# A change to a kernel

A Trainium2 kernel in raw Bass. Each change is traced through the code before it is run; then its result is given, and at the end why.

## The inputs

From the reference program:

~~~python
kernel_name = 'mk_early_fusion_d4_tok_img1024_r4_9e746f'
~~~

The reference program's inputs, by name, type and shape:

~~~text
x: float32 [16, 3, 96, 96]
txt: float32 [16, 77, 256]
L0_tok_W1: float32 [768, 256]
L0_tok_b1: float32 [256]
L0_tok_W2: float32 [256, 256]
L0_tok_b2: float32 [256]
L0_attn_W_dt: float32 [256, 256]
L0_attn_b_dt: float32 [256]
L0_attn_W_B: float32 [16, 256]
L0_attn_W_C: float32 [16, 256]
L0_attn_D_param: float32 [256]
L0_attn_A_log: float32 [256, 16]
L0_attn_gamma: float32 [256]
L0_attn_beta: float32 [256]
L0_ffn_gate_w: float32 [15, 256]
L0_ffn_fc1_w: float32 [15, 512, 256]
L0_ffn_fc1_b: float32 [15, 512]
L0_ffn_geglu_mult: float32 [15, 256]
L0_ffn_fc2_w: float32 [15, 256, 256]
L0_ffn_fc2_b: float32 [15, 256]
L0_ffn_s_fc1_w: float32 [1024, 256]
L0_ffn_s_fc1_b: float32 [1024]
L0_ffn_s_geglu_mult: float32 [512]
L0_ffn_s_fc2_w: float32 [256, 512]
L0_ffn_s_fc2_b: float32 [256]
L1_attn_W_f: float32 [768, 256]
L1_attn_b_f: float32 [768]
L1_attn_W_down: float32 [256, 384]
L1_ffn_W_fc: float32 [1024, 256]
L1_ffn_ln_w: float32 [1024]
L1_ffn_ln_b: float32 [1024]
L1_ffn_W_proj: float32 [256, 1024]
L2_attn_W_theta: float32 [64, 256]
L2_attn_W_phi: float32 [64, 256]
L2_attn_W_g: float32 [256, 256]
L2_ffn_w_gate: float32 [1024, 256]
L2_ffn_w_up: float32 [1024, 256]
L2_ffn_w_down: float32 [256, 1024]
L3_attn_params: float32 [16, 136]
L3_attn_Wv: float32 [256, 256]
L3_attn_bv: float32 [256]
L3_attn_Wo: float32 [256, 256]
L3_attn_bo: float32 [256]
L3_ffn_w_router: float32 [256, 8]
L3_ffn_w1: float32 [8, 256, 1024]
L3_ffn_b1: float32 [8, 1024]
L3_ffn_w2: float32 [8, 1024, 256]
L3_ffn_b2: float32 [8, 256]
~~~

## The kernel

This version passes the check below. Parts that the changes do not touch are left out, as marked.

~~~python
import numpy as np
import concourse.bass as bass
from concourse import mybir
from contextlib import ExitStack
F32 = mybir.dt.float32
F16 = mybir.dt.float16
I32 = mybir.dt.int32
U32 = mybir.dt.uint32
ALU = mybir.AluOpType
ACT = mybir.ActivationFunctionType
AX = mybir.AxisListType
NB = 16
L = 113
LP = 36
D = 256
KC = D // 128
GB = 4
NG = NB // GB
GT = GB * L
T = NB * L
WS = 64.0
ROWS = ((0, 112), (112, 1))
EPS = 1e-5
def wait_alone(eng, core, sem, value):
    if not isinstance(value, int):
        value = eng.to_reg(value)
    eng.wait_ge(core.gate, 1)
    eng.wait_ge(sem, value)
# ... lines 29 to 31 left out
    def step(self, ins):
        ins.then_inc(self.sem, 1)
        self.n += 1
        self.eng.wait_ge(self.sem, self.base + self.n)
# ... lines 36 to 41 left out
    def sb(self, name, shape, dt=F32):
        return self.ctx.enter_context(self.nc.sbuf_tensor(f"{self.name}_{name}", shape, dt))
# ... lines 44 to 59 left out
def split_weights(st, core, loads, again=()):
# ... lines 61 to 84 left out
    def sb(self, name, shape, dt=F32):
        return self.ctx.enter_context(self.nc.sbuf_tensor(name, shape, dt, side="right"))
# ... lines 87 to 97 left out
    def high(self, act, n):
        act.wait_ge(self.landed[n], 16)
        act.activation(self.loads[n][2], self.buf[n][:], ACT.Copy, scale=WS).then_inc(self.hi_done, 1)
    def low(self, dve, n):
        dve.wait_ge(self.hi_done, n + 1)
        dve.scalar_tensor_tensor(self.loads[n][3], self.buf[n][:], WS, self.loads[n][2], ALU.mult, ALU.subtract)
# ... lines 104 to 129 left out
        dram, out, scale = self.mats[i]
# ... lines 131 to 151 left out
class SharedWeights:
    FC = 4
    def __init__(self, early):
        FC = self.FC
        self.s1_hi, self.s1_lo = (early.sb(f"shared_{n}", [128, KC, 2 * FC * 128], F16) for n in ("s1_hi", "s1_lo"))
        self.s2_hi, self.s2_lo = (early.sb(f"shared_{n}", [128, FC, D], F16) for n in ("s2_hi", "s2_lo"))
        self.b1 = early.sb("shared_b1", [128, 2 * FC])
        self.b2_hi, self.b2_lo = early.sb("shared_b2_hi", [1, D], F16), early.sb("shared_b2_lo", [1, D], F16)
class GruWeights:
    EC = 3
    def __init__(self, early):
        EC = self.EC
# ... lines 164 to 166 left out
class GeluWeights:
    FC, HF = 8, 1024
# ... lines 169 to 177 left out
class GluWeights:
    FC, HF = 8, 1024
# ... lines 180 to 329 left out
def mm3(pe, out, w_hi, w_lo, x_hi, x_lo, start, stop):
    pe.matmul(out, w_hi, x_hi, start=start, stop=False)
    pe.matmul(out, w_hi, x_lo, start=False, stop=False)
    return pe.matmul(out, w_lo, x_hi, start=False, stop=stop)
# ... lines 334 to 349 left out
def stage_tokens(nc, core, d, m):
    PC = 6
# ... lines 352 to 355 left out
        w1_hi, w1_lo = st.sb("w1_hi", [128, PC, D], F16), st.sb("w1_lo", [128, PC, D], F16)
        w2_hi, w2_lo = st.sb("w2_hi", [128, KC, D], F16), st.sb("w2_lo", [128, KC, D], F16)
        b2_hi, b2_lo = st.sb("b2_hi", [1, D], F16), st.sb("b2_lo", [1, D], F16)
        b1 = st.sb("b1", [128, KC])
# ... lines 360 to 413 left out
                def step(at):
                    copy_tokens(at)
                    mw.low(dve, at)
# ... lines 417 to 472 left out
def stage_features(nc, core, name, src, affine=None, full=None, rows=None):
    with Stage(nc, name) as st:
# ... lines 475 to 484 left out
        with nc.Block() as block:
# ... lines 486 to 522 left out
            def _(act):
                for i in range(NG // 2):
                    for u in range(2):
                        for c in range(KC):
                            cols = bass.ds(i * (2 * GT) + u * GT, GT)
                            act.wait_ge(tp_ready, i * 4 + (u * KC + c + 1))
                            if affine is not None:
                                act.activation(core.xt_hi[:, c, cols], tp[u][c][:, 0:GT], ACT.Identity,
                                               bias=affine[1][:, c:c + 1],
                                               scale=affine[0][:, c:c + 1]).then_inc(hi_done, 1)
# ... lines 533 to 603 left out
def need(eng, sem, value):
    if not isinstance(value, int) or value > 0:
        eng.wait_ge(sem, value)
NS = 16
def stage_ssm_inputs(nc, core, d, ssm):
    with Stage(nc, "ssmin") as st:
# ... lines 610 to 613 left out
        row, low = st.sb("row", [128, 1], I32), st.sb("low", [128, 1])
# ... lines 615 to 627 left out
        with nc.Block() as block:
# ... lines 629 to 655 left out
            def _(act):
# ... lines 657 to 663 left out
                for i in range(NG):
                    for c in range(KC):
                        act.wait_ge(pd_ready, i * 2 + (c + 1))
                        act.activation(az[c][:], pd[c][:, 0:GT], ACT.Abs, bias=b_dt[:, c:c + 1],
                                       scale=1.0 / WS).then_inc(pd_abs, 1)
# ... lines 669 to 707 left out
def stage_ssm_scan(nc, core, ssm):
    R = 4
    UN = KC * NS
    with Stage(nc, "scan") as st:
# ... lines 712 to 714 left out
        pb, py = ([st.ps(f"{n}{j}", [128, 512]) for j in range(2)] for n in ("pb", "py"))
# ... lines 716 to 723 left out
        with nc.Block() as block:
# ... lines 725 to 744 left out
            def _(pe):
# ... lines 746 to 762 left out
                def turn(q, c):
                    pe.wait_ge(y_out, q * KC + (c + 1))
                    need(pe, added, q * KC + c)
                    for j in range(GB):
                        last = pe.transpose(pt[0:L, j, :], yt[c][:, j * L:(j + 1) * L], core.ident[:])
                    last.then_inc(turned, 1)
# ... lines 769 to 784 left out
            def _(act):
                act.wait_ge(zeroed, KC)
                def copy_out(q):
                    for c in range(KC):
                        act.wait_ge(summed, q * UN + (UN - KC + c + 1))
                        need(act, turned, q * KC)
                        act.activation(yt[c][:], py[c][:, 0:GT], ACT.Copy).then_inc(y_out, 1)
                def body(q, behind):
                    cols = bass.ds(q * GT, GT)
                    for n in range(NS):
                        act.wait_ge(c_ready, q * NS + (n + 1))
                        need(act, weighed, q * UN + KC * (n - 1))
                        act.activation(ct[n % 2][:], pc[:, 0:GT], ACT.Copy).then_inc(c_copied, 1)
                        for c in range(KC):
                            u = n * KC + c
                            need(act, scanned, q * UN + (u + 1 - KC))
                            act.activation(abar[c][:, 0:GT].rearrange("p (b t) -> p b t", t=L)[:, :, 1:L],
                                           ssm.dt[:, c, cols].rearrange("p (b t) -> p b t", t=L)[:, :, 1:L],
                                           ACT.Exp, scale=ssm.a[:, c * NS + n:c * NS + n + 1]).then_inc(decay, 1)
# ... lines 804 to 808 left out
            def _(dve):
                for c in range(KC):
                    dve.memset(abar[c][:, 0:GT].rearrange("p (b t) -> p b t", t=L)[:, :, 0:1], 0.0).then_inc(zeroed, 1)
                def add_y(q, c):
                    dve.wait_ge(turned, q * KC + (c + 1))
# ... lines 814 to 838 left out
class At:
    def __init__(self, i, c, n=4):
        self.i, self.c, self.n, self.j = i, c, n, i * n + c
    def of(self, depth):
        return self.c % depth, self.i * (self.n // depth) + self.c // depth
    def __add__(self, k):
        return At(self.i, self.c + k, self.n)
def steps(eng, n, body):
    for c in range(n % 4):
        body(At(0, c))
    with eng.Fori(0, n // 4) as i:
        for c in range(4):
            body(At(i, n % 4 + c))
PACK = 6
class Moe:
    def __init__(self, name, experts, picks, in_chunks, hid_chunks, gelu, mult, norm):
        self.name, self.E, self.K, self.NF, self.FH = name, experts, picks, in_chunks, hid_chunks
        self.gelu, self.mult, self.norm = gelu, mult, norm
        self.blocks = (picks * T + 127 * experts) // 128
        self.blocks += 1 - self.blocks % 2
        self.words = -(-self.blocks // PACK)
        self.halves = 2 if KC * in_chunks * 128 > 1024 else 1
        self.steps = experts * self.halves
    def buffers(self, nc, ctx, weights):
        def sb(name, shape, dt, ctx=ctx):
            return ctx.enter_context(nc.sbuf_tensor(f"{self.name}_{name}", shape, dt))
        self.b1 = sb("b1", [128, self.E, self.NF], F32)
        self.router_hi, self.router_lo = (sb(n, [128, KC * self.E], F16) for n in ("router_hi", "router_lo"))
        self.b2_hi, self.b2_lo = (sb(n, [self.E, D], F16) for n in ("b2_hi", "b2_lo"))
        self.weight, self.slot = sb("weight", [L, NB, self.K], F32), sb("slot", [128, NB, self.K], U32)
        self.ids, self.expert = sb("ids", [128, self.blocks], U32), sb("expert", [1, self.blocks], I32)
        self.packed = sb("packed", [1, self.words], I32)
        self.w1_hi, self.w1_lo = (sb(n, [128, self.E, KC, self.NF * 128], F16, weights) for n in ("w1_hi", "w1_lo"))
# ... lines 872 to 877 stand in the diff
        self.n1 = KC * m.NF * 128
        self.buf = [st.sb(f"wbuf{p}", [128, (self.n1 + m.FH * D) // m.halves]) for p in range(depth)]
        self.landed, self.hi_done, self.lo_done = ([st.sem(f"w_{n}{p}") for p in range(depth)]
                                                   for n in ("landed", "hi", "lo"))
        self.small, self.ready = st.sem("small_landed"), st.sem("mult_ready")
        self.w1h, self.w1l, self.w2h, self.w2l = (w[:].rearrange("p e k n -> p e (k n)")
                                                  for w in (m.w1_hi, m.w1_lo, m.w2_hi, m.w2_lo))
        if m.mult:
            self.gain = st.sb("gain", [128, m.E, m.FH])
        self.router, self.b2 = st.sb("router", [128, KC * m.E]), st.sb("b2", [m.E, D])
    def parts(self, at, w1, w2):
        m, n1, buf = self.m, self.n1, self.buf[at.of(self.depth)[0]]
        if m.halves == 2:
            half, expert = at.of(2)
            return [((w1, w2)[half][:, bass.ds(expert, 1), :], buf[:], None)]
        e = bass.ds(at.j, 1)
        return [(w1[:, e, :], buf[:, 0:n1], None)] + [
            (w2[:, e, f * D:(f + 1) * D], buf[:, n1 + f * D:n1 + (f + 1) * D],
             self.gain[:, e, f:f + 1].rearrange("p a b -> p (a b)")) for f in range(m.FH)]
    def load_small(self, sp):
# ... lines 898 to 900 left out
        sp.dma_start(m.b1[:], d[m.name + "b1"]).then_inc(self.small, 16)
        sp.dma_start(self.router[:], d[m.name + "router"]).then_inc(self.small, 16)
        sp.dma_start(self.b2[:], d[m.name + "b2"]).then_inc(self.small, 16)
    def load(self, sp, at):
        b, uses = at.of(self.depth)
        sp.wait_ge(self.lo_done[b], uses)
        sp.dma_start(self.buf[b][:].rearrange("p (a n) -> p a n", a=1),
                     self.d[self.m.name + "w"][:, bass.ds(at.j, 1), :]).then_inc(self.landed[b], 16)
    def high(self, act, at):
        b, uses = at.of(self.depth)
        act.wait_ge(self.landed[b], uses * 16 + 16)
        for dst, src, g in self.parts(at, self.w1h, self.w2h):
            ins = act.activation(dst, src.rearrange("p (a n) -> p a n", a=1), ACT.Copy if g is None
                                 else ACT.Identity, scale=WS if g is None else g)
        ins.then_inc(self.hi_done[b], 1)
    def scale_small(self, dve):
# ... lines 917 to 922 left out
        else:
            dve.tensor_scalar(m.b1[:], m.b1[:], WS, None, ALU.mult).then_inc(self.ready, 2)
# ... lines 925 to 928 left out
        dve.scalar_tensor_tensor(m.b2_lo[:], self.b2[:], WS, m.b2_hi[:], ALU.mult,
                                 ALU.subtract).then_inc(self.ready, 1)
        dve.wait_ge(self.ready, 5)
    def low(self, dve, at):
        b, uses = at.of(self.depth)
        dve.wait_ge(self.hi_done[b], uses + 1)
        for (dst, src, g), (hi, _, _) in zip(self.parts(at, self.w1l, self.w2l),
                                             self.parts(at, self.w1h, self.w2h)):
            ins = dve.scalar_tensor_tensor(dst, src.rearrange("p (a n) -> p a n", a=1),
                                           WS if g is None else g, hi, ALU.mult, ALU.subtract)
        ins.then_inc(self.lo_done[b], 1)
def stage_route(nc, core, m, d):
    E, K, N = m.E, m.K, m.blocks
    with Stage(nc, m.name + "r") as st:
# ... lines 943 to 968 left out
        (log_ready, log_out, shifted, exped, masks, hot_ready, counts, blocks_hot, blocks_numbered, lanes_hot, ids_ready,
         comb_done, turned, comb_high, comb_split) = (st.sem(n) for n in (
# ... lines 971 to 980 left out
        with nc.Block() as block:
            @block.gpsimd
            def _(pool):
# ... lines 984 to 1000 left out
                for q in range(NG):
                    pool.wait_ge(blocks_hot, q + 1)
                    g = slice(q * GB, (q + 1) * GB)
                    pool.tensor_tensor(by_seq[:, g, :], by_seq[:, g, :], token[:, g].unsqueeze(2)
                                       .to_broadcast([L, GB, K * N]), ALU.mult).then_inc(blocks_numbered, 1)
            @block.tensor
            def _(pe):
# ... lines 1008 to 1020 left out
                for q in range(NG):
# ... lines 1022 to 1026 left out
                    last.then_inc(turned, 1)
# ... lines 1028 to 1044 left out
            def _(act):
                act.preload_act_table(ACT.Exp)
                act.wait_ge(log_ready, 1)
                act.activation(logit[:], plog[:], ACT.Copy, scale=1.0 / WS).then_inc(log_out, 1)
                act.wait_ge(shifted, 1)
                act.activation(prob[:], part[:], ACT.Exp).then_inc(exped, 1)
                for q in range(NG):
                    act.wait_ge(turned, q + 1)
                    act.activation(comb_hi[:, q * GT:(q + 1) * GT], pcomb[q % 2][:, 0:GT],
                                   ACT.Copy).then_inc(comb_high, 1)
            @block.vector
            def _(dve):
# ... lines 1057 to 1061 left out
                dve.tensor_tensor(part[:], logit[:], over_e(top[:]), ALU.subtract).then_inc(shifted, 1)
# ... lines 1063 to 1066 left out
                for b in range(NB):
                    ins = dve.max(vals[:, b, :], prob[:, b, :])
                ch.step(ins)
                for b in range(NB):
                    ins = dve.max_index(idx[:, b, :], vals[:, b, :], prob[:, b, :])
                ch.step(ins)
                ch.step(dve.tensor_copy(idxf[:], idx[:]))
                for k in range(K):
                    ins = dve.tensor_tensor(hot[k][:], iota_e[:].unsqueeze(1).to_broadcast([L, NB, E]),
# ... lines 1076 to 1096 left out
                def split_comb(q):
                    dve.wait_ge(comb_high, q + 1)
                    dve.tensor_tensor(comb_lo[:, q * GT:(q + 1) * GT], pcomb[q % 2][:, 0:GT],
                                      comb_hi[:, q * GT:(q + 1) * GT], ALU.subtract).then_inc(comb_split, 1)
# ... lines 1101 to 1131 left out
                for q in range(NG):
                    add_bias(q * 2)
                    hot_rows(dve, lane_hot, iota_p, lane, q).then_inc(lanes_hot, 1)
                    add_bias(q * 2 + 1)
                ch.step(dve.tensor_tensor(past[:], bend[0:1, :].unsqueeze(1).to_broadcast([1, N, E]),
                                          iota_n[0:1, :].unsqueeze(2).to_broadcast([1, N, E]), ALU.is_le))
                dve.wait_ge(places, 1 + PACK)
                numbers = owner[:].rearrange("p w c -> p (w c)")[:, 0:N]
                ch.step(dve.tensor_reduce(out=numbers, in_=past[:], op=ALU.add, axis=AX.X))
                ch.step(dve.tensor_scalar(owner[:], owner[:], E - 1.0, None, ALU.min))
                dve.tensor_copy(m.expert[:], numbers)
                ch.step(dve.tensor_tensor(place[:], place[:], owner[:], ALU.mult))
                ch.step(dve.tensor_reduce(out=word[:], in_=place[:], op=ALU.add, axis=AX.X))
                ch.step(dve.tensor_copy(m.packed[:], word[:]))
                dve.wait_ge(ids_ready, 1)
                ch.step(dve.tensor_copy(m.ids[:], pids[:]))
# ... lines 1148 to 1161 stand in the diff
        py = [st.ps(f"py{p}", [128, 512]) for p in two]
        idx_ready, gathered, turned = ([st.sem(f"{n}{p}") for p in four] for n in ("idx_ready", "gathered", "turned"))
        xb_ready, h_ready, b1_ready, gate_ready, a_ready, hi_ready, lo_ready, y_ready, y_out, stored = (
# ... lines 1165 to 1170 stand in the diff
            @block.gpsimd
            def _(pool):
                if prepare is not None:
                    prepare.on_pool(pool)
                def gather(at):
                    p, before = at.of(4)
                    wait_alone(pool, core, turned[p], before)
                    pool.tensor_copy(idx[p][:], m.ids[:, bass.ds(at.j, 1)]).then_inc(idx_ready[p], 1)
                    wait_alone(pool, core, idx_ready[p], before + 1)
                    pool.indirect_dma_start(xg[p][:], None, m.rows[:, :],
                                            bass.IndirectOffsetOnAxis(ap=idx[p][:, 0:1], axis=0)
                                            ).then_inc(gathered[p], 16)
# ... lines 1183 to 1189 stand in the diff
                    bias(at)
                for n in range(3):
                    gather(At(0, n))
                steps(pool, N - 3, step)
                for n in range(N - 3, N):
                    bias(At(0, n))
            @block.tensor
            def _(pe):
                words = nc.values_load_multi_w_load_instructions(
                    m.packed[0:1, 0:m.words], engines=[mybir.EngineType.PE], min_val=0, max_val=16 ** PACK - 1)[1]
                def expert(n):
# ... lines 1201 to 1323 stand in the diff
                    p, before = at.of(2)
                    sp.wait_ge(y_out[p], before + 1)
                    sp.dma_start(m.out[bass.ds(at.j * 128, 128), :], yo[p][:]).then_inc(stored[p], 16)
                if prepare is not None:
                    prepare.on_sync(sp)
                steps(sp, N, store)
                if prepare is not None:
                    prepare.at_end(sp)
                sp.wait_ge(stored[0], 16 * ((N + 1) // 2))
                sp.wait_ge(stored[1], 16 * (N // 2))
class Combine:
    def __init__(self, st, m):
        self.m = m
        self.got = [[st.sb(f"got{j}{k}", [128, D]) for k in range(m.K)] for j in range(GB)]
        self.gathered = [st.sem(f"gathered{j}") for j in range(GB)]
        self.added, self.picks_added = st.sem("added"), st.sem("picks_added")
    def gather(self, pool, core):
        m = self.m
        for b in range(NB):
# ... lines 1343 to 1345 left out
            for k in range(m.K):
                pool.indirect_dma_start(self.got[j][k][:], None, m.out[:, :],
                                        bass.IndirectOffsetOnAxis(ap=m.slot[:, b, k:k + 1], axis=0)
                                        ).then_inc(self.gathered[j], 16)
    def add(self, dve, core, q, j):
        m = self.m
        dve.wait_ge(self.gathered[j], (q + 1) * (16 * m.K))
        b = bass.ds(q * GB + j, 1)
        for k in range(m.K):
            ins = dve.scalar_tensor_tensor(core.h[:, b, :], self.got[j][k][0:L, :].unsqueeze(1),
                                           m.weight[:, b, k:k + 1].rearrange("p a b -> p (a b)"), core.h[:, b, :],
                                           ALU.mult, ALU.add)
            if k < m.K - 1:
                ins.then_inc(self.picks_added, 1)
                dve.wait_ge(self.picks_added, (q * GB + j) * (m.K - 1) + (k + 1))
        ins.then_inc(self.added, 1)
def stage_combine(nc, core, m, out):
    with Stage(nc, m.name + "c") as st:
        combine = Combine(st, m)
        stored = st.sem("stored")
        rows = out.rearrange("b t d -> t b d")
        with nc.Block() as block:
            @block.sync
            def _(sp):
                for q in range(NG):
                    sp.wait_ge(combine.added, (q + 1) * GB)
                    for r, n in ROWS:
                        sp.dma_start(rows[r:r + n, q * GB:(q + 1) * GB, :],
                                     core.h[r:r + n, q * GB:(q + 1) * GB, :]).then_inc(stored, 16)
                sp.wait_ge(stored, 16 * len(ROWS) * NG)
# ... lines 1376 to 1382 left out
def stage_shared(nc, core, d, m, w, middle):
    FC = w.FC
    with Stage(nc, "shared") as st:
        s1_hi, s1_lo, s2_hi, s2_lo, b1, b2_hi, b2_lo = w.s1_hi, w.s1_lo, w.s2_hi, w.s2_lo, w.b1, w.b2_hi, w.b2_lo
        middle = middle(st)
        two, R = range(2), 3
        gate, a32 = ([st.sb(f"{n}{r}", [128, GT]) for r in range(R)] for n in ("gate", "a32"))
        a_hi, a_lo = ([st.sb(f"{n}{p}", [128, FC, GT], F16) for p in two] for n in ("a_hi", "a_lo"))
# ... lines 1391 to 1393 left out
        x_ready, g_ready, gated, a_ready, hi_ready, lo_ready = (st.sem(n) for n in (
# ... lines 1395 to 1397 left out
        with nc.Block() as block:
# ... lines 1399 to 1405 left out
            def _(pe):
                def features(q):
                    cols = slice(q * GT, (q + 1) * GT)
                    for f in range(FC):
                        n = q * FC + f
                        if n >= R:
                            pe.wait_ge(a_ready, n - R + 1)
# ... lines 1413 to 1418 left out
                def outputs(q):
                    pe.wait_ge(lo_ready, q * FC + FC)
# ... lines 1421 to 1437 left out
            def _(act):
                def high(q, f):
                    n = q * FC + f
                    act.wait_ge(a_ready, n + 1)
                    if f == 0 and q >= 2:
                        act.wait_ge(o_ready[0], (q - 1) * 2)
                        act.wait_ge(o_ready[1], (q - 1) * 2)
                    act.activation(a_hi[q % 2][:, f, :], a32[n % R][:], ACT.Copy).then_inc(hi_ready, 1)
                for q in range(NG):
                    for f in range(FC):
# ... lines 1448 to 1451 left out
                        act.activation(gate[n % R][:], pg[n % R][:, 0:GT], ACT.Gelu, bias=b1[:, FC + f:FC + f + 1],
                                       scale=1.0 / WS).then_inc(gated, 1)
# ... lines 1454 to 1458 left out
            def _(dve):
                def low(q, f):
                    n = q * FC + f
                    dve.wait_ge(hi_ready, n + 1)
                    dve.tensor_tensor(a_lo[q % 2][:, f, :], a32[n % R][:], a_hi[q % 2][:, f, :],
                                      ALU.subtract).then_inc(lo_ready, 1)
                    combine.add(dve, core, q, f)
# ... lines 1466 to 1488 left out
def stage_gru(nc, core, d, w, late):
    EC = w.EC
    LS = L + 1
    with Stage(nc, "gru") as st:
        wf_hi, wf_lo, wd_hi, wd_lo, bf, nbf = w.wf_hi, w.wf_lo, w.wd_hi, w.wd_lo, w.bf, w.nbf
        late = late(st)
        two = range(2)
# ... lines 1496 to 1501 left out
        k_ready, x_ready, sig_ready, sum_ready, drive_ready, scanned, hi_ready, lo_ready = (
# ... lines 1503 to 1505 left out
        N = NG * EC
        unit = lambda n: divmod(n, EC)
        groups = lambda t: t.rearrange("p (b t) -> p b t", t=L)
        with nc.Block() as block:
# ... lines 1510 to 1545 left out
            def _(act):
                act.wait_ge(edges, 4)
                def gates(n):
# ... lines 1549 to 1551 left out
                    act.activation(keep[p][:, :, 1:LS], groups(pk[p][:, 0:GT]), ACT.Sigmoid, bias=nbf[:, e:e + 1],
                                   scale=-1.0 / WS)
                    act.activation(zg[p][:], pk[p][:, 0:GT], ACT.Sigmoid, bias=bf[:, e:e + 1], scale=1.0 / WS)
                    act.wait_ge(x_ready, n + 1)
                    act.activation(sx[p][:], px[p][:, 0:GT], ACT.Sigmoid, bias=bf[:, EC + e:EC + e + 1],
                                   scale=1.0 / WS)
                    act.activation(rx[p][:], px[p][:, 0:GT], ACT.Relu, bias=bf[:, EC + e:EC + e + 1],
                                   scale=1.0 / WS).then_inc(sig_ready, 1)
# ... lines 1560 to 1613 left out
def stage_bit_gelu(nc, core, d, w):
    FC, HF = 8, 1024
    wq, wp, lnw, lnb = w.wq, w.wp, w.lnw, w.lnb
    with Stage(nc, "bgm") as st:
        two = range(2)
# ... lines 1619 to 1623 left out
        a_hi, a_lo = ([st.sb(f"{n}{p}", [128, FC, GT], F16) for p in two] for n in ("a_hi", "a_lo"))
        ph = [st.ps(f"ph{p}", [L, HF]) for p in two]
# ... lines 1626 to 1628 left out
        h_ready, gelu_done, stats, aggr, normed = (st.sem(n) for n in (
            "h_ready", "gelu_done", "stats", "aggr", "normed"))
        eps_added = st.sem("eps_added")
        t_ready, hi_ready, full_ready, lo_ready = (st.sem(n) for n in (
# ... lines 1633 to 1645 left out
        with nc.Block() as block:
# ... lines 1647 to 1654 left out
            def _(pe):
                def hidden(q, u, j):
                    p = j % 2
                    need(pe, gelu_done, q * GB + (j - 1))
                    tok = bass.ds(q * GT + j * L, L)
                    for s in range(2):
                        n = 0
                        for k in range(KC):
                            for x in (core.xt_hi, core.xt_lo):
                                last = pe.matmul(ph[p][:, s * 512:(s + 1) * 512], x[:, k, tok],
                                                 wq[:, k, s * 512:(s + 1) * 512], start=n == 0, stop=n == 3)
                                n += 1
                    last.then_inc(h_ready, 1)
# ... lines 1668 to 1688 left out
                def hidden(q, u, j):
                    p = j % 2
                    act.wait_ge(h_ready, q * GB + (j + 1))
                    need(act, normed, q * GB + (j - 1))
                    act.activation(g[p][:], ph[p][:], ACT.Gelu).then_inc(gelu_done, 1)
# ... lines 1694 to 1706 left out
                def hidden(q, u, j):
                    p, n = j % 2, q * GB + j
                    if j == 0:
                        need(dve, t_ready, q * FC - FC)
                    dve.wait_ge(gelu_done, n + 1)
                    need(dve, pow_ready, n)
                    dve.bn_stats(six[:, 0, :], g[p][:, 0:512])
                    dve.bn_stats(six[:, 1, :], g[p][:, 512:1024]).then_inc(stats, 1)
                    wait_alone(dve, core, stats, n + 1)
                    dve.bn_aggr(mv[:], six[:].rearrange("p a n -> p (a n)")).then_inc(aggr, 1)
                    dve.wait_ge(aggr, n + 1)
                    dve.tensor_scalar(mv[:, 1:2], mv[:, 1:2], EPS, None, ALU.add).then_inc(eps_added, 1)
# ... lines 1719 to 1750 left out
        two = range(2)
# ... lines 1752 to 1838 left out
def stage_bit_glu(nc, core, d, w):
    FC, HF = 8, 1024
# ... lines 1841 to 1912 left out
                    def turn(at):
                        p, uses = at.of(2)
                        pe.wait_ge(quant, at.j + 1)
                        need(pe, copied[p], uses)
                        for f in range(FC):
                            last = pe.transpose(pt[p][:, f, 0:L], qi[p][:, f * 128:(f + 1) * 128],
                                                core.ident16[0:L, 0:L])
                        last.then_inc(t_ready[p], 1)
# ... lines 1921 to 1938 left out
                    def step(at):
                        halves(at.j + 1)
                        turn(at)
                        down(at + -1)
# ... lines 1943 to 1978 left out
                    def step(at, behind):
                        (p, before), j = at.of(2), at.j
                        for s_ in range(2):
                            dve.wait_ge(silu_done, j * 2 + (s_ + 1))
                            dve.scalar_tensor_tensor(gu[p][:, s_ * 512:(s_ + 1) * 512], pu[s_][:],
                                                     deq[:, bass.ds(j, 1), 1:2].rearrange("p a n -> p (a n)"),
                                                     s[s_][:], ALU.mult, ALU.mult).then_inc(gu_done, 1)
                        if behind:
                            add(at + -2)
                        dve.wait_ge(gu_done, j * 2 + 2)
                        ch = Chain(dve, chain_sem, j * 5)
                        ch.step(dve.tensor_reduce(out=amax[p][:], in_=gu[p][:], op=ALU.max, axis=AX.X,
                                                  apply_absolute_value=True))
                        ch.step(dve.tensor_scalar(amax[p][:], amax[p][:], 1e-5, None, ALU.max))
                        need(dve, o_free[p], before)
                        dve.tensor_scalar(dq[p][:], amax[p][:], scales[0:L, 2:3], 1.0 / 127.0, ALU.mult, ALU.mult)
                        ch.step(dve.reciprocal(sc[p][:], amax[p][:]))
                        ch.step(dve.tensor_scalar(sc[p][:], sc[p][:], 127.0, None, ALU.mult))
                        ch.step(dve.tensor_scalar(gu[p][:], gu[p][:], sc[p][:], MAGIC, ALU.mult, ALU.add))
                        need(dve, t_ready[p], before)
                        dve.tensor_scalar(qi[p][:], gu[p][:], MAGIC, 127.0, ALU.subtract, ALU.min).then_inc(quant, 1)
# ... lines 2000 to 2019 left out
        two = range(2)
# ... lines 2021 to 2155 left out
                def turn(at, now, ahead1, ahead2, behind):
                    j, p = at.j, at.c % 2
                    if now:
                        second_pass(j, p, 0)
                    if ahead1:
                        first_pass(j + 1, 1 - p, 0)
                    if now:
                        second_pass(j, p, 2)
                    if now:
                        weigh_v(j, p, 0)
                        weigh_v(j, p, 1)
                    if behind:
                        project_out(j - 1)
                    if ahead1:
                        first_pass(j + 1, 1 - p, 2)
                    if ahead2:
                        project_u(j + 2)
                    if ahead1:
                        project_v(j + 1)
                    if ahead1:
                        turn_peaks(j + 1)
                    if now:
                        weigh_v(j, p, 2)
                        weigh_v(j, p, 3)
# ... lines 2180 to 2211 left out
                def turn(at, now, ahead1, ahead2, behind):
                    j, p = at.j, at.c % 2
                    if now:
                        exponential(j, 0)
                        exponential(j, 1)
                        round_prob(j, 0)
                        round_prob(j, 1)
                        if isinstance(j, int) and j == 0:
                            act.wait_ge(ones_set, 4)
                        take_v(j)
                    if behind:
                        take_o(j - 1)
                    if now:
                        exponential(j, 2)
                        exponential(j, 3)
                        round_prob(j, 2)
                        round_prob(j, 3)
                        if isinstance(j, int) and j == 0:
                            act.wait_ge(mw.ready, 2)
                        mw.high(act, at)
                    if ahead2:
                        take_q(j + 2)
                    if ahead1:
                        take_qm(j + 1)
# ... lines 2236 to 2288 left out
                def turn(at, now, ahead1, ahead2, behind):
                    j, p = at.j, at.c % 2
                    if behind:
                        normalize(j - 1)
                    if now:
                        split_v(j)
                    if ahead1:
                        maxima(j + 1, 1 - p, 0)
                        maxima(j + 1, 1 - p, 1)
                    if behind:
                        split_o(j - 1)
                    if behind:
                        add(j - 1)
                    if ahead1:
                        maxima(j + 1, 1 - p, 2)
                        maxima(j + 1, 1 - p, 3)
                        repeat_peaks(j + 1, 1 - p)
                    if ahead2:
                        split_u(j + 2, p)
                    if ahead1:
                        split_peaks(j + 1, 1 - p)
                    if now:
                        mw.low(dve, at)
# ... lines 2312 to 2315 left out
        sb = lambda n, s, dt=F32: ctx.enter_context(nc.sbuf_tensor(f"ssm_{n}", s, dt))
# ... lines 2317 to 2330 left out
        core = Core()
        def sb(name, shape, dt=F32):
            return ctx.enter_context(nc.sbuf_tensor(name, shape, dt))
        core.h = sb("h", [L, NB, D])
        core.xt_hi, core.xt_lo = sb("xt_hi", [128, KC, T], F16), sb("xt_lo", [128, KC, T], F16)
        core.ident, core.ident16 = sb("ident", [128, 128]), sb("ident16", [128, 128], F16)
        core.ones16, core.eps = sb("ones16", [128, 128], F16), sb("eps", [128, 1])
        core.mean, core.rstd = sb("mean", [L, NB]), sb("rstd", [L, NB])
        core.gate = nc.alloc_semaphore("gate", Stage.available.pop(0))
# ... lines 2340 to 2389 left out
def kmajor(w):
    K, N = w.shape
# ... lines 2392 to 2465 left out
~~~

## The check

Each version is built for the chip and then run in the instruction-level simulator with its race detector on. The run must end, and the outputs must be finite and agree with the reference within bounds. A version can fail by a data race, a semaphore race, a deadlock, NaN or inf, wrong values, a read of memory that it has not written, or a refusal by the build. The simulator fills memory that was never written with NaN and refuses most reads of bytes that still belong to an earlier tile.

## Change 1, to the kernel above

~~~diff
--- before.py
+++ after.py
@@ -872,6 +872,14 @@
         self.w2_hi, self.w2_lo = (sb(n, [128, self.E, self.FH, D], F16, weights) for n in ("w2_hi", "w2_lo"))
         self.rows = nc.dram_tensor(f"{self.name}_rows", [T, D], F32, kind="Internal").ap()
         self.out = nc.dram_tensor(f"{self.name}_out", [self.blocks * 128, D], F32, kind="Internal").ap()
+    def first(self, e, k, f):
+        at, n = 2 * (k * self.NF + f) * 128, KC * self.NF * 256
+        return [w[:].rearrange("p e k n -> p (e k n)").bitcast(mybir.dt.uint8)[:, bass.ds(e * n + at, 256)].bitcast(F16)
+                for w in (self.w1_hi, self.w1_lo)]
+    def second(self, e, f):
+        at, n = 2 * f * D, self.FH * 2 * D
+        return [w[:].rearrange("p e f n -> p (e f n)").bitcast(mybir.dt.uint8)[:, bass.ds(e * n + at, 2 * D)].bitcast(F16)
+                for w in (self.w2_hi, self.w2_lo)]
 class MoeWeights:
     def __init__(self, st, m, d, depth):
         self.m, self.d, self.depth = m, d, depth
@@ -1148,14 +1156,14 @@
 def stage_experts(nc, core, m, prepare=None):
     N, NF, FH = m.blocks, m.NF, m.FH
     with Stage(nc, m.name + "x") as st:
-        two, four = range(2), range(4)
+        two, three, four = range(2), range(3), range(4)
         idx = [st.sb(f"idx{p}", [128, 1], U32) for p in four]
         xg = [st.sb(f"xg{p}", [128, D]) for p in four]
         xb = [st.sb(f"xb{p}", [128, 2 * KC, 128], F16) for p in two]
         b1 = [st.sb(f"b1{p}", [128, 1, NF]) for p in two]
         gate = [st.sb(f"gate{p}", [128, FH, 128]) for p in two] if m.gelu else None
         act32 = [st.sb(f"a{p}", [128, FH, 128]) for p in two]
-        a_hi, a_lo = ([st.sb(f"{n}{p}", [128, FH, 128], F16) for p in two] for n in ("ah", "al"))
+        a_hi, a_lo = ([st.sb(f"{n}{r}", [128, FH, 128], F16) for r in three] for n in ("ah", "al"))
         yo = [st.sb(f"yo{p}", [128, D]) for p in two]
         pt = [st.ps(f"pt{p}", [128, 1024], F16) for p in two]
         ph = [st.ps(f"ph{p}", [128, NF, 128]) for p in two]
@@ -1165,6 +1173,7 @@
             [st.sem(f"{n}{p}") for p in two] for n in (
                 "xb_ready", "h_ready", "b1_ready", "gate_ready", "a_ready", "hi_ready", "lo_ready", "y_ready",
                 "y_out", "stored"))
+        taken = a_ready if m.gelu else lo_ready
         if prepare is not None:
             prepare = prepare(st)
         with nc.Block() as block:
@@ -1183,7 +1192,7 @@
                 def bias(at):
                     p, before = at.of(2)
                     e = pool.value_load(m.expert[0:1, bass.ds(at.j, 1)], min_val=0, max_val=m.E - 1)
-                    wait_alone(pool, core, lo_ready[p], before)
+                    wait_alone(pool, core, taken[p], before)
                     pool.tensor_copy(b1[p][:], m.b1[:, bass.ds(e, 1), :]).then_inc(b1_ready[p], 1)
                 def step(at):
                     gather(at + 3)
@@ -1201,123 +1210,140 @@
                     e = (words[n // PACK] >> (4 * (n % PACK))) & 15
                     return nc.s_assert_within(e, 0, m.E - 1, skip_runtime_bounds_check_because=
                                               "the router's stage bounds each number by the last expert")
-                def turn(at):
-                    (p, before), (q, uses) = at.of(2), at.of(4)
-                    pe.wait_ge(gathered[q], uses * 16 + 16)
-                    need(pe, xb_ready[p], before)
+                def turn(n):
+                    p, q = n % 2, n % 4
+                    pe.wait_ge(gathered[q], n // 4 * 16 + 16)
+                    need(pe, xb_ready[p], n // 2)
                     for c in range(2 * KC):
                         last = pe.transpose(pt[p][:, c * 128:(c + 1) * 128],
                                             xg[q][:].bitcast(F16)[:, c * 128:(c + 1) * 128], core.ident16[:])
                     last.then_inc(turned[q], 1)
-                def first(at, e):
-                    p, before = at.of(2)
-                    pe.wait_ge(xb_ready[p], before + 1)
-                    need(pe, lo_ready[p], before)
+                def first(n, e):
+                    p = n % 2
+                    pe.wait_ge(xb_ready[p], n // 2 + 1)
+                    need(pe, taken[p], n // 2)
                     for f in range(NF):
                         for k in range(KC):
-                            w = [w[:, bass.ds(e, 1), k, f * 128:(f + 1) * 128].rearrange("p a n -> p (a n)")
-                                 for w in (m.w1_hi, m.w1_lo)]
-                            last = mm3(pe, ph[p][:, f, :], w[0], w[1], xb[p][:, k, :], xb[p][:, KC + k, :],
+                            last = mm3(pe, ph[p][:, f, :], *m.first(e, k, f), xb[p][:, k, :], xb[p][:, KC + k, :],
                                        k == 0, k == KC - 1)
                     last.then_inc(h_ready[p], 1)
-                def second(at, e):
-                    p, before = at.of(2)
-                    need(pe, y_out[p], before)
-                    pe.wait_ge(hi_ready[p], before + 1)
-                    pe.wait_ge(lo_ready[p], before + 1)
+                def second(n, e):
+                    p, r = n % 2, n % 3
+                    need(pe, y_out[p], n // 2)
+                    pe.wait_ge(hi_ready[p], n // 2 + 1)
+                    pe.wait_ge(lo_ready[p], n // 2 + 1)
                     for f in range(FH):
-                        w = [w[:, bass.ds(e, 1), f, :].rearrange("p a n -> p (a n)") for w in (m.w2_hi, m.w2_lo)]
-                        last = mm3(pe, py[p][:, 0:D], a_hi[p][:, f, :], a_lo[p][:, f, :], w[0], w[1],
+                        last = mm3(pe, py[p][:, 0:D], a_hi[r][:, f, :], a_lo[r][:, f, :], *m.second(e, f),
                                    f == 0, f == FH - 1)
                     last.then_inc(y_ready[p], 1)
-                turn(At(0, 0))
-                turn(At(0, 1))
-                ahead = expert(0)
-                first(At(0, 0), ahead)
+                e = [None] * N
+                turn(0)
+                turn(1)
+                e[0] = expert(0)
+                first(0, e[0])
+                turn(2)
+                e[1] = expert(1)
+                first(1, e[1])
                 for n in range(N):
-                    e = ahead
+                    if n + 3 < N:
+                        turn(n + 3)
                     if n + 2 < N:
-                        turn(At(0, n + 2))
-                    if n + 1 < N:
-                        ahead = expert(n + 1)
-                        first(At(0, n + 1), ahead)
-                    second(At(0, n), e)
+                        e[n + 2] = expert(n + 2)
+                        first(n + 2, e[n + 2])
+                    second(n, e[n])
                     if prepare is not None:
                         prepare.on_tensor(pe, n)
             @block.scalar
             def _(act):
-                def take_tokens(at):
-                    (p, before), (q, uses) = at.of(2), at.of(4)
-                    act.wait_ge(turned[q], uses + 1)
-                    need(act, h_ready[p], before)
+                def take_tokens(n):
+                    p = n % 2
+                    act.wait_ge(turned[n % 4], n // 4 + 1)
+                    need(act, h_ready[p], n // 2)
                     act.activation(xb[p][:].rearrange("p c n -> p (c n)"), pt[p][:, 0:2 * KC * 128],
                                    ACT.Copy).then_inc(xb_ready[p], 1)
-                def hidden(at):
-                    p, before = at.of(2)
-                    act.wait_ge(h_ready[p], before + 1)
-                    act.wait_ge(b1_ready[p], before + 1)
+                def take_gate(n):
+                    p = n % 2
+                    act.wait_ge(h_ready[p], n // 2 + 1)
+                    act.wait_ge(b1_ready[p], n // 2 + 1)
+                    need(act, a_ready[p], n // 2)
+                    for f in range(FH):
+                        ins = act.activation(gate[p][:, f, :], ph[p][:, FH + f, :], ACT.Gelu,
+                                             bias=b1[p][:, 0, FH + f:FH + f + 1], scale=1.0 / WS)
+                    ins.then_inc(gate_ready[p], 1)
+                def high(n):
+                    p, r = n % 2, n % 3
+                    if n >= 3:
+                        act.wait_ge(y_ready[(n - 3) % 2], (n - 3) // 2 + 1)
                     if m.gelu:
-                        need(act, a_ready[p], before)
-                        for f in range(FH):
-                            ins = act.activation(gate[p][:, f, :], ph[p][:, FH + f, :], ACT.Gelu,
-                                                 bias=b1[p][:, 0, FH + f:FH + f + 1], scale=1.0 / WS)
-                        ins.then_inc(gate_ready[p], 1)
-                        act.wait_ge(a_ready[p], before + 1)
-                        need(act, y_ready[p], before)
-                        act.activation(a_hi[p][:], act32[p][:], ACT.Copy).then_inc(hi_ready[p], 1)
-                    else:
-                        need(act, y_ready[p], before)
-                        for f in range(FH):
-                            ins = act.activation(a_hi[p][:, f, :], ph[p][:, f, :], ACT.Relu,
-                                                 bias=b1[p][:, 0, f:f + 1])
-                        ins.then_inc(hi_ready[p], 1)
-                def step(at):
-                    take_tokens(at + 2)
-                    hidden(at + 1)
-                take_tokens(At(0, 0))
-                take_tokens(At(0, 1))
-                hidden(At(0, 0))
-                for n in range(N - 2):
-                    step(At(0, n))
+                        act.wait_ge(a_ready[p], n // 2 + 1)
+                        act.activation(a_hi[r][:], act32[p][:], ACT.Copy).then_inc(hi_ready[p], 1)
+                        return
+                    act.wait_ge(h_ready[p], n // 2 + 1)
+                    act.wait_ge(b1_ready[p], n // 2 + 1)
+                    for f in range(FH):
+                        ins = act.activation(a_hi[r][:, f, :], ph[p][:, f, :], ACT.Relu, bias=b1[p][:, 0, f:f + 1])
+                    ins.then_inc(hi_ready[p], 1)
+                take_tokens(0)
+                take_tokens(1)
+                if m.gelu:
+                    take_gate(0)
+                    take_tokens(2)
+                    high(0)
+                    take_gate(1)
+                else:
+                    high(0)
+                    take_tokens(2)
+                    high(1)
+                for n in range(N):
+                    if m.gelu and n + 1 < N:
+                        high(n + 1)
+                    if n + 3 < N:
+                        take_tokens(n + 3)
+                    if n + 2 < N:
+                        take_gate(n + 2) if m.gelu else high(n + 2)
                     if prepare is not None:
                         prepare.on_scalar(act, n)
-                hidden(At(0, N - 1))
             @block.vector
             def _(dve):
-                def hidden(at):
-                    p, before = at.of(2)
+                def product(n):
+                    p = n % 2
                     if m.gelu:
-                        dve.wait_ge(gate_ready[p], before + 1)
-                        need(dve, hi_ready[p], before)
-                        for f in range(FH):
+                        dve.wait_ge(gate_ready[p], n // 2 + 1)
+                    else:
+                        dve.wait_ge(hi_ready[p], n // 2 + 1)
+                    need(dve, hi_ready[p], n // 2)
+                    for f in range(FH):
+                        if m.gelu:
                             ins = dve.scalar_tensor_tensor(act32[p][:, f, :], ph[p][:, f, :], b1[p][:, 0, f:f + 1],
                                                            gate[p][:, f, :], ALU.add, ALU.mult)
-                        ins.then_inc(a_ready[p], 1)
-                    else:
-                        dve.wait_ge(hi_ready[p], before + 1)
-                        for f in range(FH):
+                        else:
                             ins = dve.tensor_scalar(act32[p][:, f, :], ph[p][:, f, :], b1[p][:, 0, f:f + 1], 0.0,
                                                     ALU.add, ALU.max)
-                        ins.then_inc(a_ready[p], 1)
-                        dve.wait_ge(a_ready[p], before + 1)
-                    dve.wait_ge(hi_ready[p], before + 1)
-                    need(dve, y_ready[p], before)
-                    dve.tensor_tensor(a_lo[p][:], act32[p][:], a_hi[p][:], ALU.subtract).then_inc(lo_ready[p], 1)
-                def output(at):
-                    p, before = at.of(2)
-                    dve.wait_ge(y_ready[p], before + 1)
-                    need(dve, stored[p], before * 16)
+                    ins.then_inc(a_ready[p], 1)
+                def low(n):
+                    p, r = n % 2, n % 3
+                    dve.wait_ge(a_ready[p], n // 2 + 1)
+                    dve.wait_ge(hi_ready[p], n // 2 + 1)
+                    if n >= 3:
+                        dve.wait_ge(y_ready[(n - 3) % 2], (n - 3) // 2 + 1)
+                    dve.tensor_tensor(a_lo[r][:], act32[p][:], a_hi[r][:], ALU.subtract).then_inc(lo_ready[p], 1)
+                def output(n):
+                    p = n % 2
+                    dve.wait_ge(y_ready[p], n // 2 + 1)
+                    need(dve, stored[p], n // 2 * 16)
                     dve.tensor_scalar(yo[p][:], py[p][:, 0:D], 1.0 / (WS * WS), None,
                                       ALU.mult).then_inc(y_out[p], 1)
-                def step(at):
-                    hidden(at + 1)
-                    output(at)
-                hidden(At(0, 0))
-                for n in range(N - 1):
-                    step(At(0, n))
-                    if prepare is not None:
+                for n in range(-2, N):
+                    if m.gelu and 0 <= n + 1 < N:
+                        low(n + 1)
+                    if n + 2 < N:
+                        product(n + 2)
+                        if not m.gelu:
+                            low(n + 2)
+                    if n >= 0:
+                        output(n)
+                    if prepare is not None and n >= 0:
                         prepare.on_vector(dve, n)
-                output(At(0, N - 1))
             @block.sync
             def _(sp):
                 def store(at):
~~~

### Trace

1. Hunks in order.
 - `Moe.first` and `Moe.second` are new. They are byte-addressed views of `w1_hi/lo` and `w2_hi/lo`.
 - `a_hi`, `a_lo` go from two slots to three, with index `r = n % 3`.
 - `taken` is `a_ready` for gelu and `lo_ready` otherwise. Pool `bias` and PE `first` wait on it.
 - PE: `turn` now runs three blocks ahead and `first` two, with a list `e` of expert values.
 - ACT: `hidden` is split into `take_gate` and `high`. `on_scalar` is now called N times, formerly N-2.
 - DVE: `hidden` is split into `product` and `low`. `on_vector` is now called N times, formerly N-1.

2. Addresses in `first`. `w1_hi` is `[128, E, KC, NF*128]` F16, so element (e,k,f*128) lies at element e\*KC\*NF\*128 + k\*NF\*128 + f\*128. Doubled, that is e\*(KC\*NF\*256) + 2\*(k\*NF+f)\*128, exactly `e * n + at`. A width of 256 bytes is 128 F16. The highest end is E\*n, inside the tensor. For `second`, `[128, E, FH, D]` gives e\*FH\*2D + 2fD with width 2D bytes. Both agree. Every offset is even, so the F16 operand is element-aligned, and it is a unit-step run from dim 0's partitions.

3. Can the builder take `.bitcast(F16)` after a slice at a register offset? The printed passing code bitcasts only `xg[q][:]`, before slicing. The view has even bytes and an even offset factor, but nothing printed settles how the builder treats a runtime offset under a bitcast. This stays an open risk.

4. Call shapes. `mm3(pe, out, *m.first(...), x_hi, x_lo, start, stop)` fills eight parameters in order. In `second`, `a_hi`, `a_lo` are the stationary pair and the two w2 views the moving pair, as before. The values `e[n]`, `e[n+1]`, `e[n+2]` live together, one more than before. Each is derived from `words`, loaded once. Register pressure grows slightly.

5. Who may still read `ph[p]` when `first(n)` writes it? For gelu it waits `a_ready[p] >= n//2`. At n=2 that is 1, the increment of `product(0)`. That product waited `gate_ready[0] >= 1`, so ACT's gate read ended first. `high` and `low` read `act32`, not `ph`. For relu, `lo_ready[0] >= 1` follows `product(0)`, which follows `hi_ready`. No bank conflict arises on `ph[p]`.

6. `b1[p]`: bias(2) waits `taken[0] >= 1`. The gelu readers are `take_gate(0)` and `product(0)`, both before `a_ready`. The relu readers are `high(0)` and `product(0)`, both before `lo_ready`. For looped trips `at.of(2)` gives `before` = j//2, so the values match the plain counts.

7. `gate[p]`: `take_gate(2)` needs `a_ready[0] >= 1`, so its reader is finished. `act32[p]`: `product(2)` needs `hi_ready[0] >= 1`, so ACT's `high(0)` has read it. `low(0)` read it on DVE itself, before product(1), whose increment low(1) waits for with `a_ready[1] >= 1` ahead of product(2). DVE's `low(1)` completion is not waited on, but it uses the other `act32` slot. The Skill page on the Vector engine warns of same-engine reads after writes. Here `low` covers that case with `dve.wait_ge(a_ready[p], n // 2 + 1)`.

8. Three slots of `a_hi`. `high(3)` writes slot 0, and `act.wait_ge(y_ready[(n - 3) % 2], (n - 3) // 2 + 1)` is `y_ready[0] >= 1`, from second(0). The other reader of slot 0 is `low(0)`, and second(0) waited `lo_ready[0] >= 1`, so that read is ordered too. `high(4)` waits `y_ready[1] >= 1`, second(1), slot 1. `high(5)` waits `y_ready[0] >= 2`, second(2), slot 2. `low(n)` has the same wait for `a_lo`. Each semaphore has one incrementing engine with in-order completions, so no count can be met by a different block.

9. `pt` and `xb`. turn(3) in trip 0 needs `xb_ready[1] >= 1`, so take_tokens(1) has read `pt[1]`. take_tokens(3) needs `h_ready[1] >= 1`, so first(1) is past `xb[1]`. `py[0]`: second(2) needs `y_out[0] >= 1`. These hold in the middle too: n=10 needs counts of 5.

10. Deadlock for gelu, start. PE: turn0, turn1, first0, turn2, first1, turn3, first2, second0. ACT: tok0, tok1, gate0, tok2, high0, gate1, high1, tok3, gate2. DVE: product0, low0, product1, low1, product2, output0.
 - gate0 needs first0 and bias(0). Pool issues bias(0) after gather(3), whose `turned[3]` wait is for 0.
 - product0, then high0, then low0. gate1 needs first1 and bias(1), which follows gather(4) and `turned[0] >= 1`. Both are met.
 - first2 needs tok2 and `a_ready[0] >= 1`, met. gate2, product2 follow. second0 has hi and lo, then output0.

11. Middle trip n=10: PE turn13 needs gather(13), which Pool issues after bias(9), and that needs product(7). first12 needs tok12 and product10. second10 needs high10, low10, output8. ACT's high11 needs product11 (DVE trip 9) and second8. gate12 needs first12. DVE's low11, product12, output10 follow. Every dependency named here points to an earlier trip or an earlier entry.

12. Relu order: ACT tok0, tok1, high0, tok2, high1, then tok(n+3), high(n+2). DVE product and low per block, then output. first2 needs low0, and DVE reaches it before any output. high3 needs second0, which PE issues before first3. No cycle.

13. Last trips. With n=N-1, PE issues only second(N-1). ACT issues no block work, since high(N-1) came at n=N-2. DVE issues output(N-1), and low(N-1) came at N-2. All N blocks are counted, so the final `stored` waits hold for odd N.

14. Do the added `on_scalar` calls at N-2, N-1 and the `on_vector` call at N-1 run past a list? `on_tensor` already received all N. The bodies are left out, so no guard can be confirmed. If they pair ACT work n with DVE work n, ACT's trip n still never needs DVE's trip n, so no new cycle is visible.

15. Space: one extra slot each of `a_hi` and `a_lo` adds 512\*FH bytes per partition. The totals are left out and cannot be formed. PSUM is unchanged.

16. Weighing. The riskiest new access is the third-slot overwrite of `a_hi`, closed by the `y_ready[(n - 3) % 2]` wait together with second's `lo_ready` wait. The remaining doubts are the bitcast over a runtime offset, SBUF room and the unseen `prepare` bodies. None shows a fault in the printed lines. The forecast is a pass, with a build refusal as the likeliest alternative.

Verdict before the run: it passes the check (chance of passing: 76 in 100).

### Result

The version passed the check. It also gave the right result on a Trainium2 chip.

## Why change 1 passed

A near version read memory that it had not written, or went out of bounds:

~~~text
RuntimeError: Attempt to read data for sbuf tensor m0_w1h_0_77 (id: 29) accessed memory that's potentially conflicting with
  - m0_w1_hi (line 864, 
~~~

From that version to this one:

~~~diff
--- before.py
+++ after.py
@@ -869,22 +869,16 @@
         self.ids, self.expert = sb("ids", [128, self.blocks], U32), sb("expert", [1, self.blocks], I32)
         self.packed = sb("packed", [1, self.words], I32)
-        per1, per2 = KC * self.NF * 128, self.FH * D
-        (self.w1_hi, at1_hi), (self.w1_lo, at1_lo) = (
-            (sb(n, [128, self.E, KC, self.NF * 128], F16, weights), nc.sbuf_base - 2 * self.E * per1)
-            for n in ("w1_hi", "w1_lo"))
-        (self.w2_hi, at2_hi), (self.w2_lo, at2_lo) = (
-            (sb(n, [128, self.E, self.FH, D], F16, weights), nc.sbuf_base - 2 * self.E * per2)
-            for n in ("w2_hi", "w2_lo"))
-        def pieces(name, at, per, width):
-            return [nc.alloc_sbuf_tensor_at(f"{self.name}_{name}_{i}", [128, self.E * per - i * width], F16,
-                                            offset=at + 2 * i * width) for i in range(per // width)]
-        self.pieces1 = [pieces(n, at, per1, 128) for n, at in (("w1h", at1_hi), ("w1l", at1_lo))]
-        self.pieces2 = [pieces(n, at, per2, D) for n, at in (("w2h", at2_hi), ("w2l", at2_lo))]
+        self.w1_hi, self.w1_lo = (sb(n, [128, self.E, KC, self.NF * 128], F16, weights) for n in ("w1_hi", "w1_lo"))
+        self.w2_hi, self.w2_lo = (sb(n, [128, self.E, self.FH, D], F16, weights) for n in ("w2_hi", "w2_lo"))
         self.rows = nc.dram_tensor(f"{self.name}_rows", [T, D], F32, kind="Internal").ap()
         self.out = nc.dram_tensor(f"{self.name}_out", [self.blocks * 128, D], F32, kind="Internal").ap()
     def first(self, e, k, f):
-        return [w[k * self.NF + f][:, bass.ds(e * (KC * self.NF * 128), 128)] for w in self.pieces1]
+        at, n = 2 * (k * self.NF + f) * 128, KC * self.NF * 256
+        return [w[:].rearrange("p e k n -> p (e k n)").bitcast(mybir.dt.uint8)[:, bass.ds(e * n + at, 256)].bitcast(F16)
+                for w in (self.w1_hi, self.w1_lo)]
     def second(self, e, f):
-        return [w[f][:, bass.ds(e * (self.FH * D), D)] for w in self.pieces2]
+        at, n = 2 * f * D, self.FH * 2 * D
+        return [w[:].rearrange("p e f n -> p (e f n)").bitcast(mybir.dt.uint8)[:, bass.ds(e * n + at, 2 * D)].bitcast(F16)
+                for w in (self.w2_hi, self.w2_lo)]
 class MoeWeights:
     def __init__(self, st, m, d, depth):
@@ -1317,6 +1311,5 @@
                         dve.wait_ge(gate_ready[p], n // 2 + 1)
                     else:
-                        dve.wait_ge(h_ready[p], n // 2 + 1)
-                        dve.wait_ge(b1_ready[p], n // 2 + 1)
+                        dve.wait_ge(hi_ready[p], n // 2 + 1)
                     need(dve, hi_ready[p], n // 2)
                     for f in range(FH):
~~~

The place that could most easily break is the new weight operand. `first` and `second` slice `w1_hi`, `w1_lo`, `w2_hi` and `w2_lo` through `.bitcast(mybir.dt.uint8)[:, bass.ds(e * n + at, 256)].bitcast(F16)` (width `2 * D` in `second`). The handle stays the one that `MoeWeights` fills through `m.w1_hi` and its fellows. The bytes are right too: expert stride `KC * self.NF * 256`, piece offset `2 * (k * self.NF + f) * 128`, 256 bytes for 128 F16 values.

The near version laid further tensors over those bytes with `alloc_sbuf_tensor_at`, named `w1h_0` and so on. Its message names a read of `m0_w1h_0_77` conflicting with `m0_w1_hi`: an alias that never owned the written bytes. The deciding rule comes from the message and the stated check: most reads are refused where the bytes belong to another tensor. Views of the owner avoid it. Whether the aliases would compute correctly on a chip is not run.

The schedule also holds. Block n+3 reuses a slot of `a_hi` only after `y_ready` of block n, and `second` had waited for `lo_ready`. On the relu side `dve.wait_ge(hi_ready[p], n // 2 + 1)` keeps ScalarE and VectorE from reading `ph[p]` together, which the Trainium skill's PSUM page counts as a collision, reads against reads included.

The trace in hindsight. The forecast was right. Step 2 decided it: its byte arithmetic recounts correctly. It did not ask which tensor owns the bytes, the point on which the near version failed, and step 16 ranked the `a_hi` overwrite as the riskiest access instead.

Step 13 is false for relu: "high(N-1) came at n=N-2" and "low(N-1) came at N-2". There `high(n + 2)` and `low(n + 2)` run, so both came at n=N-3; N-2 holds for gelu only. The conclusion stands.

The result settles step 3's doubt about the bitcast over a runtime offset, step 4's register pressure and step 15's space. Step 14 rested on left-out `prepare` bodies; the pass shows that the extra calls do no harm here.

To carry over. When a change gives a weight buffer a new addressing form, check the byte offsets and also that the read still goes through the tensor that was written, since the simulator refuses most reads of those bytes through a second tensor laid over them.
